# A change to a kernel

A Trainium2 kernel in raw Bass. Each change is traced through the code before it is run; then its result is given, and at the end why.

## The inputs

From the reference program:

~~~python
kernel_name = 'mk_lm_tower_d1_tok_ids256_r4_ffdf00'
~~~

The reference program's inputs, by name, type and shape:

~~~text
x: int32 [2, 2048]
mask_BS_i0_1: int32 [2, 2048]
itok_BS_0_299: int32 [2, 2048]
L0_tok_skill_w: float32 [21]
L0_tok_skill_b: float32 [21]
L0_tok_att_w: float32 [21]
L0_tok_att_b: float32 [21]
L0_tok_mast_w: float32 [22]
L0_tok_mast_b: float32 [22]
L0_tok_proj_w: float32 [64, 64]
L0_tok_proj_b: float32 [64]
L0_attn_W_in: float32 [256, 64]
L0_attn_conv_w: float32 [128, 128]
L0_attn_conv_b: float32 [128]
L0_attn_x_proj_w: float32 [2, 48, 128]
L0_attn_dt_w: float32 [2, 128, 16]
L0_attn_dt_b: float32 [2, 128]
L0_attn_A_logs: float32 [256, 16]
L0_attn_Ds: float32 [256]
L0_attn_ln_w: float32 [128]
L0_attn_ln_b: float32 [128]
L0_attn_W_out: float32 [64, 128]
L0_ffn_route_id: int32 [64]
L0_ffn_Wi: float32 [128, 64]
L0_ffn_bi: float32 [128]
L0_ffn_Wr: float32 [2, 16, 128, 128]
L0_ffn_br: float32 [2, 16, 128]
L0_ffn_Ws: float32 [2, 1, 128, 128]
L0_ffn_bs: float32 [2, 1, 128]
L0_ffn_Wo: float32 [64, 128]
L0_ffn_bo: float32 [64]
~~~

## The kernel

This version passes the check below. Parts that the changes do not touch are left out, as marked.

~~~python
from contextlib import ExitStack
import concourse.bass as bass
from concourse import mybir
F32 = mybir.dt.float32
BF16 = mybir.dt.bfloat16
I32 = mybir.dt.int32
U16 = mybir.dt.uint16
ALU = mybir.AluOpType
ACT = mybir.ActivationFunctionType
AX = mybir.AxisListType
ds = bass.ds
B, L = 2, 2048
NSK = 75
E = 64
DI = 128
K = 2
N = 16
R = 16
HID = 128
NX = 16
NL = 2
NR = 64
TG = B * L // NR
T = B * L
NC = T // 128
CB = L // 128
CH = 1024
HC = 512
SL = 256
NSEG = B * K * (L // CH)
UN = 4
IT = N // UN
NF = 4
FR = 3 * 3 * NF
BR = 96
BCR = 112
EPS = 1e-5
BIG = 1e17
Q = T // HC
GQ = HC // TG
CF = {}
# ... lines 42 to 46 left out
CFW = _at
CBF = {"tri": (0, 128), "ind": (128, 128 + CB * CB), "ident": (128 + CB * CB, 256 + CB * CB)}
CBW = 256 + CB * CB
CHN = ["conv_b", "dt_b0", "dt_b1", "d0", "d1", "ln_w", "ln_b", "bi", "bo"]
def segment(s):
    b, r = divmod(s, 4)
    return b, (0, 0, 1, 1)[r], (0, 1, 1, 0)[r]
def bass_lm_tower(nc, tok, consts, constb, cmask, chan, tokm, projt, wint, convt, xbc, xdt, dtw, alog, wout, wit, ws, wo,
                  wr, brb, route, routeb, wsum, out):
    with ExitStack() as ctx:
        def sb(name, shape, dt=F32):
            return ctx.enter_context(nc.sbuf_tensor(name, shape, dt))
        def sem(name):
            return ctx.enter_context(nc.semaphore(name))
        ps = ctx.enter_context(nc.psum_tensor("ps", [128, 8, 512], F32))
# ... lines 62 to 92 left out
        ysv = sb("ysv", [DI, CH])
# ... lines 94 to 111 left out
        GC = 3 * 128
# ... lines 113 to 120 left out
        dl = sb("dl", [DI, 2, CH])
        du = sb("du", [DI, 2, CH])
        pr = sb("pr", [BCR, 2, CH], BF16)
        xe = sb("xe", [DI, CH])
        xl = sb("xl", [DI, CH])
        xh = sb("xh", [BCR, CH], BF16)
        xr = sb("xr", [BCR, CH])
        xm = sb("xm", [BCR, CH], BF16)
# ... lines 129 to 158 left out
        x_ready, x_exp, x_hi, x_min, x_rest, x_ln, x_mid, x_parts, x_delta, x_du = (sem(n) for n in (
            "x_ready", "x_exp", "x_hi", "x_min", "x_rest", "x_ln", "x_mid", "x_parts", "x_delta", "x_du"))
        b_ready, b_copied, c_ready, a_ready, mul_done, scan_done = (sem(n) for n in (
            "b_ready", "b_copied", "c_ready", "a_ready", "mul_done", "scan_done"))
        carry_saved, p_done, sum_done, y_taken = (sem(n) for n in (
            "carry_saved", "p_done", "sum_done", "y_taken"))
# ... lines 165 to 170 left out
        out_stored = [sem(f"out_stored{p}") for p in range(2)]
        def con(name, rows=128):
            a, b_ = CF[name]
            return cf[0:rows, a:b_]
        def chn(name, rows=128):
            i = CHN.index(name)
            return ch[0:rows, i:i + 1]
        def cb_view(ap):
            return ap.rearrange("p (b c) -> p c b", b=B)
        def prepared(s, it):
            return it if s == 0 else 2 + (s - 1) * IT + it
        def slice_at(s, it):
            b, k, c = segment(s)
            return b * L + c * CH + (it * SL if k == 0 else it * -SL + (IT - 1) * SL)
        def phys(k, h):
            return h if k == 0 else 1 - h
        def cbn(name, rows=128):
            a, b_ = CBF[name]
            return cbf[0:rows, a:b_]
        def is_first(it):
            return isinstance(it, int)
        def opt_ge(eng, s, v, ok):
            if ok:
                eng.wait_ge(s, v)
        def snapped(eng, v):
            return v if isinstance(v, int) else eng.snap(v)
        block = ctx.enter_context(nc.Block())
        @block.sync
        def _(sp):
            sp.dma_start(tk[:], tok).then_inc(s_tok, 16)
            sp.dma_start(cf[:], consts).then_inc(s_con, 16)
            sp.dma_start(cbf[:], constb.bitcast(BF16)).then_inc(s_cb, 16)
            sp.dma_start(cm[:], cmask.bitcast(BF16)).then_inc(s_cm, 16)
            sp.dma_start(si[:], ws).then_inc(s_si, 16)
            sp.dma_start(wall, wr.rearrange("x i l j -> i x l j")).then_inc(s_wall, 16)
            for dst, src in ((al, alog), (wou, wout), (wi_, wit), (wo_, wo), (br, brb), (rtb, routeb), (rt, route)):
                sp.dma_start(dst[:], src).then_inc(s_late, 16)
            sp.wait_ge(si_ready, 1)
            sp.wait_ge(wall_summed, 1)
            sp.dma_start(wsum[0:NX].rearrange("x i l j -> i x l j"), wall).then_inc(wsum_stored, 16)
            sp.dma_start(wsum[NX], si[:]).then_inc(wsum_stored, 16)
            def experts(q):
                for g in range(GQ):
                    e = sp.value_load(slot[0:1, ds(q * GQ + g, 1)], min_val=0, max_val=NX)
                    sp.dma_start(we[:, g, :, :], wsum[ds(e, 1)].rearrange("o i l j -> i (o l) j")
                                 ).then_inc(we_loaded[0], 16)
            sp.wait_ge(route_step, 5)
            sp.wait_ge(wsum_stored, 32)
            experts(0)
            with sp.Fori(0, Q // 2 - 1) as qq:
                sp.wait_ge(q_l1, 2 * qq + 1)
                experts(2 * qq + 2)
                for p in range(2):
                    sp.wait_ge(q_out, 2 * qq + p + 1)
                    sp.dma_start(out[:, ds((2 * qq + p) * HC, HC)], ot[0:E, p, :]).then_inc(out_stored[p], 16)
            for q in (Q - 2, Q - 1):
                sp.wait_ge(q_out, q + 1)
                sp.dma_start(out[:, q * HC:(q + 1) * HC], ot[0:E, q % 2, :]).then_inc(out_stored[q % 2], 16)
            for p in range(2):
                sp.wait_ge(out_stored[p], 16 * Q // 2)
        @block.gpsimd
        def _(pool):
            pool.wait_ge(s_cm, 16)
            pool.tensor_copy(cmf[:], cm[:]).then_inc(cmf_ready, 1)
            pool.wait_ge(s_con, 16)
            pool.wait_ge(si_ready, 1)
            pool.wait_ge(s_wall, 16)
            pool.tensor_tensor(wall, wall, si[:].unsqueeze(1).to_broadcast([HID, NX, NL, HID]), ALU.add
                               ).then_inc(wall_summed, 1)
            pool.tensor_copy(selb[:], con("sel").unsqueeze(2).to_broadcast([128, 2 * N, 128])).then_inc(sel_ready, 1)
            pool.wait_ge(route_step, 5)
            pool.wait_ge(wsum_stored, 32)
            def experts(q):
                for g in range(GQ):
                    e = pool.value_load(slot[0:1, ds(q * GQ + g, 1)], min_val=0, max_val=NX)
                    pool.dma_start(we[:, GQ + g, :, :], wsum[ds(e, 1)].rearrange("o i l j -> i (o l) j")
                                   ).then_inc(we_loaded[1], 16)
            experts(1)
            def product(s, it, j):
                st = s * N + it * UN + j
                pool.wait_ge(b_copied, 2 * st + 2)
                pool.tensor_tensor(bv[:, j, :], bv[:, j, :], du[:, s % 2, :], ALU.mult).then_inc(mul_done, 1)
            for s in range(NSEG):
                pool.wait_ge(x_du, prepared(s + 1, 0))
                for j in range(UN):
                    product(s, 0, j)
                with pool.Fori(1, IT) as it:
                    for j in range(UN):
                        product(s, it, j)
            with pool.Fori(0, Q // 2 - 1) as qq:
                pool.wait_ge(q_l1, 2 * qq + 2)
                experts(2 * qq + 3)
        @block.scalar
        def _(act):
            for dst, src in ((tm, tokm), (pt, projt), (win, wint), (cvt, convt), (xb, xbc), (xd, xdt), (dw, dtw),
                             (ch, chan)):
                act.dma_start(dst[:], src).then_inc(s_w, 16)
            act.preload_act_table_set("natural_log_exp_and_others")
            act.wait_ge(set1, 1)
            act.activation(w2[:], ps[0:E, 7, 0:FR], ACT.Copy).then_inc(set1_sb, 1)
            act.activation(wdt[:], ps[:, 6, 256:512].rearrange("p (k d) -> p k d", k=K), ACT.Copy).then_inc(set1_sb, 1)
            act.wait_ge(set2, 1)
            act.activation(gx[:], ps[:, 5, 0:FR], ACT.Copy).then_inc(set2_sb, 1)
            act.wait_ge(gram_ready, 1)
            act.activation(gram[:], ps[:, 4, 0:NF * NF], ACT.Copy).then_inc(gram_sb, 1)
            act.wait_ge(s_late, 16 * 7)
            act.activation(na[:], al[:], ACT.Exp).then_inc(exp_a, 1)
            act.wait_ge(exp_a, 1)
            act.activation(na[:], na[:], ACT.Copy, scale=-1.0).then_inc(neg_a, 1)
            act.wait_ge(tot_ready, 2)
            act.activation(tot[:], ps[0:CB, 0, 0:B * NSK], ACT.Copy).then_inc(tot_sb, 1)
            act.activation(totr[:], ps[0:CB, 0, 256:256 + B * NSK], ACT.Copy).then_inc(tot_sb, 1)
            act.wait_ge(ss_ready, 4)
            act.activation(ss[:, 2, :], ss[:, 1, :], ACT.Ln).then_inc(rstd_ready, 1)
            act.wait_ge(rstd_ready, 1)
            act.activation(ss[:, 0, :], ss[:, 2, :], ACT.Exp, scale=-0.5).then_inc(rstd_ready, 1)
            for i in range(2):
                act.wait_ge(fts_ready, i + 1)
                act.activation(f36[:, 1, i * 1024:(i + 1) * 1024], ps[0:FR, i, :].bitcast(BF16), ACT.Copy
                               ).then_inc(fts_act, 1)
            for w, (dst, bias) in enumerate(((u, chn("conv_b")), (z, 0.0))):
                if w == 1:
                    act.wait_ge(wsum_stored, 32)
                with act.Fori(0, B) as b:
                    for i in range(4):
                        act.wait_ge(xz_ready, w * Q + b * 4 + i + 1)
                        act.activation(dst[:, ds(b * L + i * HC, HC)], ps[:, 4 + i, :], ACT.Silu, bias=bias
                                       ).then_inc(xz_done, 1)
            act.preload_act_table_set("natural_log_exp_and_others")
            def prep_exp(s, it, t0, width, bank, bc, o):
                _, k, _ = segment(s)
                act.wait_ge(x_ready, prepared(s, it) + 1)
                act.activation(xe[:, o:o + width], bank[:, :], ACT.Exp, bias=chn(f"dt_b{k}")).then_inc(x_exp, 1)
                act.activation(xh[:, o:o + width], bc, ACT.Copy).then_inc(x_hi, 1)
            def prep_ln(s, it, width, o):
                act.wait_ge(x_min, prepared(s, it) + 1)
                act.activation(xl[:, o:o + width], xe[:, o:o + width], ACT.Ln, bias=1.0).then_inc(x_ln, 1)
                act.wait_ge(x_rest, prepared(s, it) + 1)
                act.activation(xm[:, o:o + width], xr[:, o:o + width], ACT.Copy).then_inc(x_mid, 1)
            for i in range(2):
                prep_exp(0, i, i * HC, HC, ps[:, 1 + 2 * i, :], ps[0:BCR, 2 * i, :], i * HC)
            for i in range(2):
                prep_ln(0, i, HC, i * HC)
            def copy_b(s, n, j, h):
                s, n = (s + 1, n - N) if is_first(n) and n >= N else (s, n)
                g = 2 * (s * N + n) + h
                t = phys(segment(s)[1], h) * HC
                act.wait_ge(b_ready, g + 1)
                act.activation(bv[:, j, t:t + HC], ps[:, 7, :], ACT.Copy).then_inc(b_copied, 1)
            def state(s, n, j, ahead):
                _, k, _ = segment(s)
                for h in range(2):
                    g = 2 * (s * N + n) + h
                    t = phys(k, h) * HC
                    opt_ge(act, scan_done, g - 1, not (s == 0 and is_first(n) and n == 0))
                    if ahead:
                        copy_b(s, n + 2, (j + 2) % UN, h)
                    act.activation(ps[:, 2 + h, :], dl[:, s % 2, t:t + HC], ACT.Exp,
                                   scale=na[:, ds(k * N + n, 1)]).then_inc(a_ready, 1)
            def turn(s, it):
                for j in range(UN):
                    if j == 1 and s + 1 < NSEG:
                        prep_exp(s + 1, it, None, SL, ps[:, 6, SL:2 * SL], ps[0:BCR, 6, 0:SL], 0)
                    state(s, it * UN + j, j, not (s == NSEG - 1 and is_first(it) and it == IT - 1 and j >= 2))
                    if j == 1 and s + 1 < NSEG:
                        prep_ln(s + 1, it, SL, 0)
            act.wait_ge(neg_a, 1)
            act.wait_ge(x_delta, 2)
            for n in range(2):
                for h in range(2):
                    copy_b(0, n, n, h)
            for s in range(NSEG):
                act.wait_ge(x_delta, prepared(s + 1, 0))
                turn(s, 0)
                with act.Fori(1, IT - 1) as it:
                    turn(s, it)
                turn(s, IT - 1)
            def last(q, p):
                a, b_, c_, d = (4 * p + i for i in range(4))
                def s1():
                    act.activation(sq[:, p, :], u[:, ds(q * HC, HC)], ACT.Square).then_inc(q_sq, 1)
                def s2():
                    act.wait_ge(q_var, q + 1)
                    act.activation(rs[:, p, :], ps[:, b_, :], ACT.Ln, bias=eps[:, 0:1]).then_inc(q_ln, 1)
                def s3():
                    act.wait_ge(q_ln, q + 1)
                    act.activation(rs[:, p, :], rs[:, p, :], ACT.Exp, scale=-0.5).then_inc(q_rs, 1)
                def s4():
                    act.wait_ge(q_o, q + 1)
                    act.activation(h1[0:E, p, :], ps[0:E, c_, :], ACT.Copy).then_inc(q_h1, 1)
                def s5():
                    act.wait_ge(q_o, q + 1)
                    act.activation(sq[E:128, p, :], ps[E:128, c_, :], ACT.Square).then_inc(q_sq2, 1)
                def s6():
                    act.wait_ge(q_var2, q + 1)
                    act.activation(rs[E:128, p, :], ps[E:128, b_, :], ACT.Ln, bias=eps[E:128, 0:1]).then_inc(q_ln2, 1)
                def s7():
                    act.wait_ge(q_ln2, q + 1)
                    act.activation(rs[E:128, p, :], rs[E:128, p, :], ACT.Exp, scale=-0.5).then_inc(q_rs2, 1)
                def s8():
                    act.wait_ge(q_w, q + 1)
                    act.activation(fa[:, p, :], ps[:, a, :], ACT.Relu, bias=chn("bi")).then_inc(q_f0, 1)
                def s9():
                    act.wait_ge(q_l0, q + 1)
                    act.activation(fb[:, p, :], ps[:, c_, :], ACT.Relu).then_inc(q_f1, 1)
                def s10():
                    act.wait_ge(q_l1, q + 1)
                    act.activation(fa[:, p, :], ps[:, d, :], ACT.Relu).then_inc(q_f2, 1)
                return (s1, s2, s3, s5, s4, s6, s7, s8, s9, s10)
            act.wait_ge(y_taken, 6)
            with act.Fori(0, Q // 2) as qq:
                both = [last(2 * qq + p, p) for p in range(2)]
# ... lines 383 to 386 left out
        def _(dve):
# ... lines 388 to 396 left out
            dve.wait_ge(onehot, 1)
            dve.tensor_tensor(ohq, oh, rv, ALU.mult).then_inc(onehot_r, 1)
            dve.wait_ge(s_si, 16)
            dve.tensor_tensor(si[:], si[:], con("ident").unsqueeze(1).to_broadcast([HID, NL, HID]), ALU.add
                              ).then_inc(si_ready, 1)
            dve.wait_ge(s_w, 16 * 8)
            dve.tensor_reduce(pmean[0:E + 1, 0:1], pt[:, 0:E], AX.X, ALU.add).then_inc(proj_c, 1)
            dve.wait_ge(proj_c, 1)
            dve.tensor_scalar(pmean[0:E + 1, 1:2], pmean[0:E + 1, 0:1], -1.0 / E, None, ALU.mult).then_inc(proj_c, 1)
            dve.wait_ge(proj_c, 2)
            dve.tensor_scalar(pt[:, E:2 * E], pt[:, 0:E], pmean[0:E + 1, 1:2], None, ALU.add).then_inc(proj_c, 1)
            dve.tensor_scalar(val[:, 0, :], tf[:, 0, :], 0.0, None, ALU.is_ge).then_inc(feat, 1)
            dve.wait_ge(feat, 1)
            dve.scalar_tensor_tensor(ft[:, 3, :], tf[:, 0, :], float(NSK), val[:, 0, :], ALU.is_lt, ALU.mult
                                     ).then_inc(feat, 1)
            dve.wait_ge(feat, 2)
            dve.tensor_tensor(ft[:, 0, :], tf[:, 0, :], ft[:, 3, :], ALU.mult).then_inc(feat, 1)
            dve.wait_ge(set1_sb, 1)
            dve.tensor_tensor(wpair[:], w2[:, 0:NF].unsqueeze(2).to_broadcast([E, NF, NF]),
                              w2[:, 0:NF].unsqueeze(1).to_broadcast([E, NF, NF]), ALU.mult).then_inc(pair_ready, 1)
            gp = ps[0:FR, 7, 0:GC]
            dve.wait_ge(set3, 1)
# ... lines 419 to 427 left out
            for w in range(2):
# ... lines 429 to 435 left out
                if w == 0:
                    dve.wait_ge(cum_used, 6)
                    dve.tensor_reduce(cb_view(ft[:, 1, :]), prod[:, 0], AX.X, ALU.add).then_inc(feat, 1)
                    dve.wait_ge(feat, 4)
                    dve.tensor_scalar(val[:, 0, :], ft[:, 1, :], 1.0, None, ALU.max).then_inc(feat, 1)
                    dve.wait_ge(feat, 5)
                    dve.reciprocal(val[:, 1, :], val[:, 0, :]).then_inc(feat, 1)
            dve.wait_ge(cum_used, 12)
            dve.tensor_reduce(cb_view(val[:, 2, :]), prod[:, 1], AX.X, ALU.add).then_inc(feat, 1)
            dve.wait_ge(feat, 7)
            dve.tensor_tensor(ft[:, 2, :], val[:, 2, :], val[:, 1, :], ALU.mult).then_inc(feat, 1)
            dve.wait_ge(feat, 8)
            dve.tensor_tensor(outer[:].rearrange("p (f g) c -> p f g c", f=NF),
                              ft.unsqueeze(2).to_broadcast([128, NF, NF, NC]),
                              ft.unsqueeze(1).to_broadcast([128, NF, NF, NC]), ALU.mult).then_inc(ss_ready, 1)
            dve.wait_ge(ss_ready, 1)
            dve.wait_ge(gram_sb, 1)
            dve.tensor_tensor(outg[:], outer[:], gram[:].unsqueeze(2).to_broadcast([128, NF * NF, NC]), ALU.mult
                              ).then_inc(ss_ready, 1)
            dve.wait_ge(ss_ready, 2)
            dve.tensor_reduce(ss[:, 0, :], outg[:].rearrange("p f c -> p c f"), AX.X, ALU.add).then_inc(ss_ready, 1)
            dve.wait_ge(ss_ready, 3)
            dve.tensor_scalar(ss[:, 1, :], ss[:, 0, :], 0.0, EPS, ALU.max, ALU.add).then_inc(ss_ready, 1)
            def in_parts(v, t0):
                fv = f2[:, v, :].rearrange("p (f c) -> p c f", f=NF)
                rv = rest[:, v, :].rearrange("p (f c) -> p c f", f=NF)
                def thrice(ap):
                    return ap.unsqueeze(2).to_broadcast([128, NC, 3, NF])
                dve.tensor_copy(parts[:, v, :, 0], thrice(fv)).then_inc(part_step, 1)
                dve.wait_ge(part_step, t0 + 1)
                dve.tensor_tensor(rv, fv, parts[:, v, :, 0, 0], ALU.subtract).then_inc(part_step, 1)
                dve.wait_ge(part_step, t0 + 2)
                dve.tensor_copy(parts[:, v, :, 1], thrice(rv)).then_inc(part_step, 1)
                dve.wait_ge(part_step, t0 + 3)
                dve.tensor_tensor(parts[:, v, :, 2], thrice(rv), parts[:, v, :, 1], ALU.subtract
                                  ).then_inc(part_step, 1)
# ... lines 472 to 482 left out
            dve.wait_ge(s_late, 16 * 7)
            dve.tensor_tensor(dsum[:], chn("d0"), chn("d1"), ALU.add).then_inc(dsum_ready, 1)
            dve.wait_ge(dsum_ready, 1)
            dve.tensor_scalar(dcen[:], con("cen128"), dsum[:, 0:1], None, ALU.mult).then_inc(dcen_ready, 1)
            dve.tensor_reduce(pmean[:, 2:3], wou[:, 0:E], AX.X, ALU.add).then_inc(wou_step, 1)
            dve.wait_ge(wou_step, 1)
            dve.tensor_scalar(pmean[:, 3:4], pmean[:, 2:3], -1.0 / E, None, ALU.mult).then_inc(wou_step, 1)
            dve.wait_ge(wou_step, 2)
            dve.tensor_scalar(wou[:, E:2 * E], wou[:, 0:E], pmean[:, 3:4], None, ALU.add).then_inc(wou_step, 1)
            dve.tensor_copy(brh[:], br[:]).then_inc(bias_step, 1)
            dve.wait_ge(bias_step, 1)
# ... lines 494 to 497 left out
            dve.wait_ge(bias_step, 3)
            dve.scalar_tensor_tensor(brp[:], brh[:], con("mbr", BR)[:, 1:2], brr[:], ALU.mult, ALU.add
                                     ).then_inc(bias_step, 1)
            dve.tensor_scalar(ohr[:], rtb[:], con("eid", BR)[:, 0:1], con("eid", BR)[:, 1:2], ALU.is_equal, ALU.max
                              ).then_inc(bias_step, 1)
            dve.tensor_copy(rtw[:, 0, :], rt[:]).then_inc(route_step, 1)
            dve.wait_ge(route_step, 1)
            dve.tensor_scalar(rtw[:, 1, :], rtw[:, 0, :], 0.0, None, ALU.is_ge).then_inc(route_step, 1)
            dve.wait_ge(route_step, 2)
            dve.scalar_tensor_tensor(rtw[:, 2, :], rtw[:, 0, :], float(NX), rtw[:, 1, :], ALU.is_lt, ALU.mult
                                     ).then_inc(route_step, 1)
            dve.wait_ge(route_step, 3)
            dve.scalar_tensor_tensor(rtw[:, 3, :], rtw[:, 0, :], -float(NX), rtw[:, 2, :], ALU.add, ALU.mult
                                     ).then_inc(route_step, 1)
            dve.wait_ge(route_step, 4)
            dve.tensor_scalar(slot[:], rtw[:, 3, :], float(NX), None, ALU.add).then_inc(route_step, 1)
            def prep_a(s, it, width, bc, o):
                t = prepared(s, it)
                dve.wait_ge(x_exp, t + 1)
                dve.tensor_scalar(xe[:, o:o + width], xe[:, o:o + width], BIG, None, ALU.min).then_inc(x_min, 1)
                dve.wait_ge(x_hi, t + 1)
                dve.scalar_tensor_tensor(xr[:, o:o + width], xh[:, o:o + width], con("mbc", BCR)[:, 0:1], bc,
                                         ALU.mult, ALU.add).then_inc(x_rest, 1)
            def prep_b(s, it, width, bank, o, u_ap, r_ap):
                b, k, c = segment(s)
                t = prepared(s, it)
                dve.wait_ge(x_mid, t + 1)
                dve.wait_ge(x_rest, t + 1)
                dve.scalar_tensor_tensor(r_ap(pr), xm[:, o:o + width], con("mbc", BCR)[:, 1:2], xr[:, o:o + width],
                                         ALU.mult, ALU.add).then_inc(x_parts, 1)
                dve.wait_ge(x_ln, t + 1)
                dve.scalar_tensor_tensor(r_ap(dl), bank, chn(f"dt_b{k}"), xl[:, o:o + width], ALU.add, ALU.max
                                         ).then_inc(x_delta, 1)
                dve.wait_ge(x_delta, t + 1)
                dve.tensor_tensor(r_ap(du), r_ap(dl), u_ap, ALU.mult).then_inc(x_du, 1)
            for i in range(2):
                prep_a(0, i, HC, ps[0:BCR, 2 * i, :], i * HC)
            for i in range(2):
                prep_b(0, i, HC, ps[:, 1 + 2 * i, :], i * HC, u[:, i * HC:(i + 1) * HC],
                       lambda x: x[:, 0, i * HC:(i + 1) * HC])
            def product(s, n, j, h, first):
                st = s * N + n
                g = 2 * st + h
                t = phys(segment(s)[1], h) * HC
                dve.wait_ge(scan_done, g + 1)
                dve.wait_ge(c_ready, g + 1)
                if h == 0:
                    opt_ge(dve, sum_done, st - UN + 1, not first)
                dve.tensor_tensor(pv[:, j, t:t + HC], ps[:, 4 + h, :], hv[:, j % 2, t:t + HC], ALU.mult
                                  ).then_inc(p_done, 1)
            def state(s, n, j):
                b, k, c = segment(s)
                start = s % 2 == 0
                st = s * N + n
                first = s == 0 and is_first(n) and n < UN
                def way(ap):
                    return ap if k == 0 else ap[:, ::-1]
                for h in range(2):
                    g = 2 * st + h
                    t = phys(k, h) * HC
                    if h == 0:
                        opt_ge(dve, p_done, 2 * st - 2, not (s == 0 and is_first(n) and n < 2))
                        dve.wait_ge(mul_done, st + 1)
                        initial = 0.0 if start else carry[:, ds(n, 1)]
                    else:
                        e = phys(k, 0) * HC + (HC - 1 if k == 0 else 0)
                        initial = hv[:, j % 2, e:e + 1]
                        dve.wait_ge(scan_done, g)
                    dve.wait_ge(a_ready, g + 1)
                    dve.tensor_tensor_scan(way(hv[:, j % 2, t:t + HC]), way(ps[:, 2 + h, :]),
                                           way(bv[:, j, t:t + HC]), initial, ALU.mult, ALU.add).then_inc(scan_done, 1)
                    if h == 1:
                        product(s, n, j, 0, first)
                    elif is_first(n) and n == 0:
                        if s > 0:
                            product(s - 1, N - 1, UN - 1, 1, False)
                    else:
                        product(s, n - 1, (j - 1) % UN, 1, first)
                if start:
                    e = CH - 1 if k == 0 else 0
                    dve.wait_ge(scan_done, 2 * st + 2)
                    dve.tensor_copy(carry[:, ds(n, 1)], hv[:, j % 2, e:e + 1]).then_inc(carry_saved, 1)
            def take_y(s):
                b, k, c = segment(s)
                y = ps[:, 0:2, :].rearrange("p w t -> p (w t)")
                uc = u[:, b * L + c * CH:b * L + (c + 1) * CH]
                dve.wait_ge(sum_done, N * (s + 1))
                if s % 4 == 0:
                    ins = dve.tensor_copy(ysv[:], y)
                elif s % 4 == 2:
                    ins = dve.tensor_copy(uc, y)
                else:
                    ins = dve.tensor_tensor(uc, ysv[:], y, ALU.add)
                ins.then_inc(y_taken, 1)
            def turn(s, it):
                nx = s + 1
                if nx < NSEG:
                    nb, nk, nc_ = segment(nx)
                    local = snapped(dve, it * SL if nk == 0 else it * -SL + (IT - 1) * SL)
                for j in range(UN):
                    state(s, it * UN + j, j)
                    if is_first(it) and it == 0 and j == 1 and s > 0 and (s - 1) % 4 != 1:
                        take_y(s - 1)
                    if j == 0 and nx < NSEG:
                        prep_a(nx, it, SL, ps[0:BCR, 6, 0:SL], 0)
                    if j == 1 and nx < NSEG:
                        prep_b(nx, it, SL, ps[:, 6, SL:2 * SL], 0,
                               u[:, ds(nb * L + nc_ * CH + local, SL)], lambda x: x[:, nx % 2, ds(local, SL)])
            for s in range(NSEG):
                turn(s, 0)
                with dve.Fori(1, IT) as it:
                    turn(s, it)
            product(NSEG - 1, N - 1, UN - 1, 1, False)
            take_y(NSEG - 1)
            def last(qq, p):
                q = 2 * qq + p
                a, b_, c_, d = (4 * p + i for i in range(4))
                def s1():
                    dve.wait_ge(q_rs, q + 1)
                    dve.scalar_tensor_tensor(tt[:, p, :], u[:, ds(q * HC, HC)], chn("ln_w"), rs[:, p, :],
                                             ALU.mult, ALU.mult
                                             ).then_inc(q_t1, 1)
                def s2():
                    dve.wait_ge(q_t1, q + 1)
                    dve.scalar_tensor_tensor(tt[:, p, :], tt[:, p, :], chn("ln_b"), z[:, ds(q * HC, HC)],
                                             ALU.add, ALU.mult).then_inc(q_t, 1)
                def s3():
                    dve.wait_ge(q_rs2, q + 1)
                    dve.tensor_tensor(hn[E:128, p, :], ps[E:128, c_, :], rs[E:128, p, :], ALU.mult).then_inc(q_hn, 1)
                def s4():
                    dve.wait_ge(q_wo, q + 1)
                    opt_ge(dve, out_stored[p], 16 * qq, not isinstance(qq, int))
                    dve.scalar_tensor_tensor(ot[0:E, p, :], ps[0:E, b_, :], chn("bo", E), h1[0:E, p, :],
                                             ALU.add, ALU.add).then_inc(q_out, 1)
                return (s1, s2, s3, s4)
            both = [last(0, p) for p in range(2)]
# ... lines 634 to 642 left out
        def _(pe):
# ... lines 644 to 656 left out
            pe.wait_ge(set1_sb, 1)
            pe.matmul(ps[:, 5, 0:FR], win[:, 0:DI], w2[:], start=True, stop=True).then_inc(set2, 1)
            pe.matmul(ps[0:FR, 7, 0:128], tm[:], pt[:], start=True, stop=True)
            pe.matmul(ps[0:FR, 7, 128 + DI:128 + 2 * DI], w2[:], win[:, DI:2 * DI], start=True, stop=True)
            pe.wait_ge(set2_sb, 1)
            pe.matmul(ps[0:FR, 7, 128:128 + DI], gx[:], cvt[:], start=True, stop=True).then_inc(set3, 1)
            pe.wait_ge(pair_ready, 1)
            pe.matmul(ps[:, 4, 0:NF * NF], con("one64", E), wpair[:].rearrange("p f g -> p (f g)"),
                      start=True, stop=True).then_inc(gram_ready, 1)
            pe.wait_ge(onehot_r, 1)
            for i in range(CB):
# ... lines 668 to 685 left out
            def parts_t(v):
                for i in range(NC):
                    m = pe.transpose(ps[0:FR, i // 8, :].bitcast(BF16)[:, i % 8 * 128:(i % 8 + 1) * 128],
                                     parts[:, v, i].rearrange("p i j f -> p (i j f)"), cbn("ident"))
                    if i % 8 == 7:
                        m.then_inc(fts_ready, 1)
# ... lines 692 to 711 left out
            parts_t(0)
            def prep(s, u_ap, bc, dt):
                k = segment(s)[1]
                pe.matmul(bc, xb[:, k, :], u_ap, start=True, stop=True)
                pe.matmul(dt, wdt[:, k, :], u_ap, start=True, stop=True).then_inc(x_ready, 1)
            pe.wait_ge(fts_dve, 6)
            pe.wait_ge(xz_done, 2)
            for i in range(2):
                prep(0, u[:, i * HC:(i + 1) * HC], ps[0:BCR, 2 * i, :], ps[:, 1 + 2 * i, :])
            xz(1)
            def spread(s, n, h, bank, which, ready):
                s, n = (s + 1, n - N) if is_first(n) and n >= N else (s, n)
                k = segment(s)[1]
                t = phys(k, h) * HC
                pe.matmul(ps[:, bank, :], selb[0:BCR, ds(which * N + n, 1), :].rearrange("p o d -> p (o d)"),
                          pr[:, s % 2, t:t + HC], start=True, stop=True).then_inc(ready, 1)
            def spread_c(s, n, h):
                g = 2 * (s * N + n) + h
                opt_ge(pe, p_done, g - 1, not (s == 0 and is_first(n) and n == 0))
                spread(s, n, h, 4 + h, 1, c_ready)
            def add_up(s, n, j, w, start, stop=False):
                st = s * N + n
                if w == 0:
                    pe.wait_ge(p_done, 2 * st + 2)
                m = pe.matmul(ps[:, w, :], con("cen128"), pv[:, j, w * HC:(w + 1) * HC], start=start, stop=stop)
                if w == 1:
                    m.then_inc(sum_done, 1)
            def begin_y(s):
                b, k, c = segment(s)
                opt_ge(pe, y_taken, (0, 1, 0, 2)[s % 4] + 3 * (s // 4), s > 0)
                if k == 0:
                    for w in range(2):
                        t = b * L + c * CH + w * HC
                        pe.matmul(ps[:, w, :], dcen[:], u[:, t:t + HC], start=True, stop=False)
            def turn(s, it):
                nx = s + 1
                for j in range(UN):
                    n = it * UN + j
                    if j == 0 and nx < NSEG:
                        nb, nk, nc_ = segment(nx)
                        local = snapped(pe, it * SL if nk == 0 else it * -SL + (IT - 1) * SL)
                        pe.wait_ge(x_delta, prepared(nx, it))
                        prep(nx, u[:, ds(nb * L + nc_ * CH + local, SL)], ps[0:BCR, 6, 0:SL], ps[:, 6, SL:2 * SL])
                    ahead = not (s == NSEG - 1 and is_first(it) and it == IT - 1 and j >= 2)
                    for h in range(2):
                        g = 2 * (s * N + n) + h
                        if ahead:
                            if is_first(n) and n + 2 == N and h == 0:
                                pe.wait_ge(x_parts, prepared(s + 2, 0))
                            pe.wait_ge(b_copied, g + 4)
                            spread(s, n + 2, h, 7, 0, b_ready)
                        if not is_first(it) or it > 0:
                            add_up(s, n - 3, (j + 1) % UN, h, False)
                        elif j == 3:
                            if h == 0 and s % 4 != 2:
                                begin_y(s)
                            add_up(s, 0, 0, h, s % 4 == 3)
                        elif s > 0:
                            add_up(s - 1, N - 3 + j, 1 + j, h, False, j == 2 and (s - 1) % 4 != 1)
                        if h == 1:
                            spread_c(s, n, 0)
                        elif not is_first(n) or n > 0:
                            spread_c(s, n - 1, 1)
                        elif s > 0:
                            spread_c(s - 1, N - 1, 1)
            pe.wait_ge(sel_ready, 1)
            pe.wait_ge(x_parts, 2)
            pe.wait_ge(x_delta, 2)
            pe.wait_ge(xz_done, 2 * Q)
            pe.wait_ge(dcen_ready, 1)
            for g in range(4):
                opt_ge(pe, b_copied, g, g > 0)
                spread(0, g // 2, g % 2, 7, 0, b_ready)
            for s in range(NSEG):
                turn(s, 0)
                with pe.Fori(1, IT - 1) as it:
                    turn(s, it)
                turn(s, IT - 1)
            spread_c(NSEG - 1, N - 1, 1)
# ... lines 791 to 793 left out
            def last(qq, p):
                q = 2 * qq + p
                a, b_, c_, d = (4 * p + i for i in range(4))
                def s2():
                    pe.wait_ge(q_sq, q + 1)
                    if not isinstance(qq, int) or q >= 2:
                        pe.wait_ge(q_out, q - 1)
                    pe.matmul(ps[:, b_, :], con("one128"), sq[:, p, :], start=True, stop=True).then_inc(q_var, 1)
                def s3():
                    pe.wait_ge(q_t, q + 1)
                    pe.matmul(ps[:, c_, :], wou[:], tt[:, p, :], start=True, stop=False)
                    pe.matmul(ps[:, c_, :], g36[:, 0:128], f36[:, 0, ds(q * HC, HC)], start=False, stop=True
                              ).then_inc(q_o, 1)
                def s5():
                    pe.wait_ge(q_sq2, q + 1)
                    pe.matmul(ps[:, b_, :], con("one64")[E:128, :], sq[E:128, p, :], start=True, stop=True
                              ).then_inc(q_var2, 1)
                def s6():
                    pe.wait_ge(q_hn, q + 1)
                    pe.matmul(ps[:, a, :], wi_[E:128, :], hn[E:128, p, :], start=True, stop=True).then_inc(q_w, 1)
                def layer(l, src, bank, ready, done):
                    def f():
                        pe.wait_ge(ready, q + 1)
                        if l == 0:
                            pe.wait_ge(we_loaded[p], 16 * GQ * (qq + 1))
                        pe.matmul(ps[:, bank, :].rearrange("p (g t) -> p g t", t=TG), brp[:, l * HID:(l + 1) * HID],
                                  ohr[:, ds(q * GQ, GQ)].unsqueeze(2).to_broadcast([BR, GQ, TG]),
                                  start=True, stop=False)
                        for g in range(GQ):
                            m = pe.matmul(ps[:, bank, g * TG:(g + 1) * TG], we[:, p * GQ + g, l, :],
                                          src[:, p, g * TG:(g + 1) * TG], start=False, stop=(g == GQ - 1))
                        m.then_inc(done, 1)
                    return f
                def s9():
                    pe.wait_ge(q_f2, q + 1)
                    pe.matmul(ps[:, b_, :], wo_[:], fa[:, p, :], start=True, stop=True).then_inc(q_wo, 1)
                return (s2, s3, s5, s6, layer(0, fa, c_, q_f0, q_l0), layer(1, fb, d, q_f1, q_l1), s9)
            pe.wait_ge(bias_step, 5)
# ... lines 832 to 841 left out
def constants():
    import numpy as np
    cf = np.zeros((128, CFW), np.float32)
    def put(name, a):
        cf[:a.shape[0], CF[name][0]:CF[name][0] + a.shape[1]] = a
# ... lines 847 to 853 left out
    put("iota", np.tile(np.arange(NSK, dtype=np.float32), (128, 1)))
    def part_masks(part):
        return np.stack([-1.0 * (part >= 1), -1.0 * (part >= 2)], 1).astype(np.float32)
# ... lines 857 to 863 left out
    put("indf", np.tile(np.eye(CB, dtype=np.float32).reshape(1, -1), (128, 1)))
# ... lines 865 to 874 left out
def kernel(**inputs):
# ... lines 876 to 883 left out
    def toks(v):
        return v.reshape(B, CB, 128).transpose(2, 0, 1).reshape(128, NC)
    def col(v):
        return np.concatenate([v, np.zeros(128 - v.shape[0], f32)])
# ... lines 888 to 900 left out
    arrays = {
# ... lines 902 to 905 left out
        "tokm": np.tile(m, (1, FR // NF)),
# ... lines 907 to 911 left out
        "wr": f["Wr"].transpose(1, 3, 0, 2), "brb": np.tile(np.pad(bb, ((0, 31 - NX), (0, 0))), (3, 1)), "route": route, "routeb": np.tile(route, (BR, 1)),
# ... lines 913 to 915 left out
    args = [nc.dram_tensor(n, v.shape, mybir.dt.from_np(v.dtype), kind="ExternalInput").ap()
            for n, v in arrays.items()]
    args.append(nc.dram_tensor("wsum", (NX + 1, HID, NL, HID), F32, kind="Internal").ap())
    args.append(nc.dram_tensor("h_t", (E, T), F32, kind="ExternalOutput").ap())
# ... lines 920 to 923 left out
~~~

## The check

Each version is built for the chip and then run in the instruction-level simulator with its race detector on. The run must end, and the outputs must be finite and agree with the reference within bounds. A version can fail by a data race, a semaphore race, a deadlock, NaN or inf, wrong values, a read of memory that it has not written, or a refusal by the build. The simulator fills memory that was never written with NaN and refuses most reads of bytes that still belong to an earlier tile.

## Change 1, to the kernel above

~~~diff
--- before.py
+++ after.py
@@ -194,6 +194,14 @@
                 eng.wait_ge(s, v)
         def snapped(eng, v):
             return v if isinstance(v, int) else eng.snap(v)
+        def prep_parts(eng, s, it, width, o, local):
+            eng.wait_ge(x_mid, prepared(s, it) + 1)
+            eng.tensor_tensor(pr[:, s % 2, ds(local, width)], xm[:, o:o + width], xr[:, o:o + width], ALU.add
+                              ).then_inc(x_parts, 1)
+        def prep_du(eng, s, it, width, local, t0):
+            eng.wait_ge(x_delta, prepared(s, it) + 1)
+            eng.tensor_tensor(du[:, s % 2, ds(local, width)], dl[:, s % 2, ds(local, width)], u[:, ds(t0, width)],
+                              ALU.mult).then_inc(x_du, 1)
         block = ctx.enter_context(nc.Block())
         @block.sync
         def _(sp):
@@ -250,13 +258,23 @@
                 st = s * N + it * UN + j
                 pool.wait_ge(b_copied, 2 * st + 2)
                 pool.tensor_tensor(bv[:, j, :], bv[:, j, :], du[:, s % 2, :], ALU.mult).then_inc(mul_done, 1)
+            def turn(s, it):
+                nx = s + 1
+                if nx < NSEG:
+                    nb, nk, nc_ = segment(nx)
+                    local = snapped(pool, it * SL if nk == 0 else it * -SL + (IT - 1) * SL)
+                for j in range(UN):
+                    product(s, it, j)
+                    if j == 1 and nx < NSEG:
+                        prep_parts(pool, nx, it, SL, 0, local)
+                    if j == 2 and nx < NSEG:
+                        prep_du(pool, nx, it, SL, local, nb * L + nc_ * CH + local)
             for s in range(NSEG):
-                pool.wait_ge(x_du, prepared(s + 1, 0))
-                for j in range(UN):
-                    product(s, 0, j)
+                if s == 0:
+                    pool.wait_ge(x_du, 2)
+                turn(s, 0)
                 with pool.Fori(1, IT) as it:
-                    for j in range(UN):
-                        product(s, it, j)
+                    turn(s, it)
             with pool.Fori(0, Q // 2 - 1) as qq:
                 pool.wait_ge(q_l1, 2 * qq + 2)
                 experts(2 * qq + 3)
@@ -301,12 +319,13 @@
                 _, k, _ = segment(s)
                 act.wait_ge(x_ready, prepared(s, it) + 1)
                 act.activation(xe[:, o:o + width], bank[:, :], ACT.Exp, bias=chn(f"dt_b{k}")).then_inc(x_exp, 1)
-                act.activation(xh[:, o:o + width], bc, ACT.Copy).then_inc(x_hi, 1)
+                act.activation(xh[:, o:o + width], bc, ACT.Identity, scale=con("mbc", BCR)[:, 0:1]).then_inc(x_hi, 1)
             def prep_ln(s, it, width, o):
                 act.wait_ge(x_min, prepared(s, it) + 1)
                 act.activation(xl[:, o:o + width], xe[:, o:o + width], ACT.Ln, bias=1.0).then_inc(x_ln, 1)
                 act.wait_ge(x_rest, prepared(s, it) + 1)
-                act.activation(xm[:, o:o + width], xr[:, o:o + width], ACT.Copy).then_inc(x_mid, 1)
+                act.activation(xm[:, o:o + width], xr[:, o:o + width], ACT.Identity, scale=con("mbc", BCR)[:, 1:2]
+                               ).then_inc(x_mid, 1)
             for i in range(2):
                 prep_exp(0, i, i * HC, HC, ps[:, 1 + 2 * i, :], ps[0:BCR, 2 * i, :], i * HC)
             for i in range(2):
@@ -327,13 +346,20 @@
                         copy_b(s, n + 2, (j + 2) % UN, h)
                     act.activation(ps[:, 2 + h, :], dl[:, s % 2, t:t + HC], ACT.Exp,
                                    scale=na[:, ds(k * N + n, 1)]).then_inc(a_ready, 1)
+            def take_y(s):
+                b, k, c = segment(s)
+                act.wait_ge(sum_done, N * (s + 1))
+                act.activation(ysv[:] if s % 4 == 0 else u[:, b * L + c * CH:b * L + (c + 1) * CH],
+                               ps[:, 0:2, :].rearrange("p w t -> p (w t)"), ACT.Copy).then_inc(y_taken, 1)
             def turn(s, it):
                 for j in range(UN):
-                    if j == 1 and s + 1 < NSEG:
+                    if j == 0 and s + 1 < NSEG:
                         prep_exp(s + 1, it, None, SL, ps[:, 6, SL:2 * SL], ps[0:BCR, 6, 0:SL], 0)
                     state(s, it * UN + j, j, not (s == NSEG - 1 and is_first(it) and it == IT - 1 and j >= 2))
-                    if j == 1 and s + 1 < NSEG:
+                    if j == 0 and s + 1 < NSEG:
                         prep_ln(s + 1, it, SL, 0)
+                    if is_first(it) and it == 0 and j == 1 and s > 0 and (s - 1) % 4 != 1:
+                        take_y(s - 1)
             act.wait_ge(neg_a, 1)
             act.wait_ge(x_delta, 2)
             for n in range(2):
@@ -345,6 +371,7 @@
                 with act.Fori(1, IT - 1) as it:
                     turn(s, it)
                 turn(s, IT - 1)
+            take_y(NSEG - 1)
             def last(q, p):
                 a, b_, c_, d = (4 * p + i for i in range(4))
                 def s1():
@@ -516,25 +543,18 @@
                 dve.wait_ge(x_exp, t + 1)
                 dve.tensor_scalar(xe[:, o:o + width], xe[:, o:o + width], BIG, None, ALU.min).then_inc(x_min, 1)
                 dve.wait_ge(x_hi, t + 1)
-                dve.scalar_tensor_tensor(xr[:, o:o + width], xh[:, o:o + width], con("mbc", BCR)[:, 0:1], bc,
-                                         ALU.mult, ALU.add).then_inc(x_rest, 1)
-            def prep_b(s, it, width, bank, o, u_ap, r_ap):
-                b, k, c = segment(s)
-                t = prepared(s, it)
-                dve.wait_ge(x_mid, t + 1)
-                dve.wait_ge(x_rest, t + 1)
-                dve.scalar_tensor_tensor(r_ap(pr), xm[:, o:o + width], con("mbc", BCR)[:, 1:2], xr[:, o:o + width],
-                                         ALU.mult, ALU.add).then_inc(x_parts, 1)
-                dve.wait_ge(x_ln, t + 1)
-                dve.scalar_tensor_tensor(r_ap(dl), bank, chn(f"dt_b{k}"), xl[:, o:o + width], ALU.add, ALU.max
+                dve.tensor_tensor(xr[:, o:o + width], xh[:, o:o + width], bc, ALU.add).then_inc(x_rest, 1)
+            def prep_b(s, it, width, bank, o, dst):
+                k = segment(s)[1]
+                dve.wait_ge(x_ln, prepared(s, it) + 1)
+                dve.scalar_tensor_tensor(dst, bank, chn(f"dt_b{k}"), xl[:, o:o + width], ALU.add, ALU.max
                                          ).then_inc(x_delta, 1)
-                dve.wait_ge(x_delta, t + 1)
-                dve.tensor_tensor(r_ap(du), r_ap(dl), u_ap, ALU.mult).then_inc(x_du, 1)
             for i in range(2):
                 prep_a(0, i, HC, ps[0:BCR, 2 * i, :], i * HC)
             for i in range(2):
-                prep_b(0, i, HC, ps[:, 1 + 2 * i, :], i * HC, u[:, i * HC:(i + 1) * HC],
-                       lambda x: x[:, 0, i * HC:(i + 1) * HC])
+                prep_b(0, i, HC, ps[:, 1 + 2 * i, :], i * HC, dl[:, 0, i * HC:(i + 1) * HC])
+                prep_parts(dve, 0, i, HC, i * HC, i * HC)
+                prep_du(dve, 0, i, HC, i * HC, i * HC)
             def product(s, n, j, h, first):
                 st = s * N + n
                 g = 2 * st + h
@@ -577,38 +597,22 @@
                     e = CH - 1 if k == 0 else 0
                     dve.wait_ge(scan_done, 2 * st + 2)
                     dve.tensor_copy(carry[:, ds(n, 1)], hv[:, j % 2, e:e + 1]).then_inc(carry_saved, 1)
-            def take_y(s):
-                b, k, c = segment(s)
-                y = ps[:, 0:2, :].rearrange("p w t -> p (w t)")
-                uc = u[:, b * L + c * CH:b * L + (c + 1) * CH]
-                dve.wait_ge(sum_done, N * (s + 1))
-                if s % 4 == 0:
-                    ins = dve.tensor_copy(ysv[:], y)
-                elif s % 4 == 2:
-                    ins = dve.tensor_copy(uc, y)
-                else:
-                    ins = dve.tensor_tensor(uc, ysv[:], y, ALU.add)
-                ins.then_inc(y_taken, 1)
             def turn(s, it):
                 nx = s + 1
                 if nx < NSEG:
-                    nb, nk, nc_ = segment(nx)
+                    nk = segment(nx)[1]
                     local = snapped(dve, it * SL if nk == 0 else it * -SL + (IT - 1) * SL)
                 for j in range(UN):
-                    state(s, it * UN + j, j)
-                    if is_first(it) and it == 0 and j == 1 and s > 0 and (s - 1) % 4 != 1:
-                        take_y(s - 1)
                     if j == 0 and nx < NSEG:
                         prep_a(nx, it, SL, ps[0:BCR, 6, 0:SL], 0)
-                    if j == 1 and nx < NSEG:
-                        prep_b(nx, it, SL, ps[:, 6, SL:2 * SL], 0,
-                               u[:, ds(nb * L + nc_ * CH + local, SL)], lambda x: x[:, nx % 2, ds(local, SL)])
+                    state(s, it * UN + j, j)
+                    if j == 0 and nx < NSEG:
+                        prep_b(nx, it, SL, ps[:, 6, SL:2 * SL], 0, dl[:, nx % 2, ds(local, SL)])
             for s in range(NSEG):
                 turn(s, 0)
                 with dve.Fori(1, IT) as it:
                     turn(s, it)
             product(NSEG - 1, N - 1, UN - 1, 1, False)
-            take_y(NSEG - 1)
             def last(qq, p):
                 q = 2 * qq + p
                 a, b_, c_, d = (4 * p + i for i in range(4))
@@ -739,10 +743,12 @@
             def begin_y(s):
                 b, k, c = segment(s)
                 opt_ge(pe, y_taken, (0, 1, 0, 2)[s % 4] + 3 * (s // 4), s > 0)
-                if k == 0:
-                    for w in range(2):
-                        t = b * L + c * CH + w * HC
+                for w in range(2):
+                    t = b * L + c * CH + w * HC
+                    if k == 0:
                         pe.matmul(ps[:, w, :], dcen[:], u[:, t:t + HC], start=True, stop=False)
+                    else:
+                        pe.matmul(ps[:, w, :], con("ident"), ysv[:, w * HC:(w + 1) * HC], start=True, stop=False)
             def turn(s, it):
                 nx = s + 1
                 for j in range(UN):
@@ -765,7 +771,7 @@
                         elif j == 3:
                             if h == 0 and s % 4 != 2:
                                 begin_y(s)
-                            add_up(s, 0, 0, h, s % 4 == 3)
+                            add_up(s, 0, 0, h, False)
                         elif s > 0:
                             add_up(s - 1, N - 3 + j, 1 + j, h, False, j == 2 and (s - 1) % 4 != 1)
                         if h == 1:
~~~

### Trace

1. The hunks in order.
 - New helpers `prep_parts` (xm, xr to pr, `x_parts`) and `prep_du` (dl, u to du, `x_du`).
 - Pool: `turn` interleaves products with both helpers; `wait_ge(x_du, prepared(s + 1, 0))` shrinks to one wait of 2 at s=0.
 - Scalar: xh and xm become Identity with a `mbc` scale; `prep_exp`/`prep_ln` move to j=0; `take_y` arrives (ps banks 0,1 to ysv or u, `y_taken`).
 - Vector: xr becomes a plain add; `prep_b` keeps only dl; `take_y` leaves; `prep_a` moves ahead of the j=0 state.
 - Tensor: `begin_y` adds identity times ysv for k=1; `add_up(s, 0, ...)` no longer starts a group.

2. Arithmetic and operands. xr is now (mbc0*bc rounded into xh) + bc, and pr is (mbc1*xr rounded into xm) + xr. The mask entries are 0 or -1, so rounding commutes with them and the values match the old form. Scalar reads PSUM, and the `mbc` scale is a per-partition [112,1] column. Pool touches only xm, xr, pr, dl, u, du and bv, all in SBUF. `con("ident")` is already used by the vector code for `si`. These are legal and written.

3. Is the accumulation into banks 0 and 1 still right? `segment` gives k=0,c=0; k=0,c=1; k=1,c=1; k=1,c=0 for s%4 = 0..3. For s%4=2 there is no `begin_y`, so it continues the group of s%4=1. For s%4=3, `begin_y` starts with ident times ysv, and the following matmul accumulates. `y_taken` before s=3 must be 2, from segments 0 and 2. The old ysv + y is reproduced.

4. Can vector overwrite xr while Pool still reads it? The next `prep_a` follows the vector state for j=3, which waits `mul_done` for j=3. Pool issues that product after `prep_parts` at j=1, and each core works through its own share in order. xm is rewritten only after the next `x_rest`. Both close on `mul_done`.

5. Does Pool overwrite pr while tensor still reads the old half? At s, the last reader of pr[(s+1)%2] is `spread_c(s - 1, N - 1, 1)`, at j=0,h=0. Pool waits `x_mid`, which scalar reaches after state(s,0), whose h=1 `copy_b` needs `b_ready` from the spread at j=0,h=1. That spread is issued after `spread_c`, and the Trainium skill's TensorE page says matmuls complete in program order. This closes.

6. Are du and dl ordered? Pool's `prep_du` waits `x_delta`, produced by vector after state j=0. The new product(s+1,0,0) reads the last du slice, written by Pool two instructions earlier, with no `x_du` wait. Its `b_copied` wait is met by scalar's state(s,14), gated by scans only through n=13, so no semaphore covers that slice. The access is on the same partitions, and the Trainium skill's GPSIMD page describes each core as starting instruction N+1 after finishing its own share of N, with the stale-read hazard lying between different cores. It remains a lesser doubt about the detector.

7. Can the moved `take_y` block scalar? Scalar runs `act.wait_ge(sum_done, N * (s + 1))` for the old segment, placed after `state(s, 1)` of the new one. For new segment 1 it is `take_y(0)`, waiting `sum_done` ≥ 16.
 - In segment 0, `add_up` covers n=0 at it=0,j=3 and then n-3 for n=4..15, that is 1..12: 13 increments.
 - In segment 1, j=0 adds n=13 and j=1 adds n=14: 15.
 - The 16th is `add_up(0, 15, 3, w=1)`, at j=2, h=1 on the tensor queue.

8. What does tensor need before that matmul? In the same h iteration, ahead of it, stands `pe.wait_ge(b_copied, g + 4)`. With s=1, n=2, h=1: g = 2*(16+2)+1 = 37, so the wait is for `b_copied` ≥ 41. `ahead` is true there.

9. How many copies has scalar made on reaching `take_y(0)`? The opening loop makes 4. Segment 0 makes two for each of n=0..15, giving 36. In segment 1, state(1,0) copies n=2 (37, 38) and state(1,1) copies n=3 (39, 40). The count is 40. The 41st is `copy_b(1, 4, 0, 0)` inside state(1,2), h=0, which stands after `take_y(0)` on the scalar stream. All `b_copied` increments come from scalar's `copy_b`.

10. Does anything loosen the cycle? At j=2,h=0 tensor needs 40, which is available, and issues `add_up` for w=0 only; `sum_done` is incremented only when w == 1. At h=1 it stops on 41 with `sum_done` at 15. Scalar stops on 16 with `b_copied` at 40. Neither queue can step past its wait. The old code had vector do `take_y`: scalar's state(1,2), h=0 needed `scan_done` ≥ 35, and vector had completed 36 scans by then, so the 41st copy went through. The move closes a loop that was open.

11. Does the run get as far as segment 1? Through segment 0, `prep_exp` at j=0 waits only for tensor's `prep`, which waits for the previous `x_delta`. Vector's `prep_a` then follows `x_exp` and `x_hi`, and Pool's parts follow `x_mid`. At n=3,h=1 tensor needs `b_copied` ≥ 11, and scalar supplies the 11th at state(0,3), h=0. The end-of-segment wait `x_parts` ≥ 6 is met after Pool's it=3, j=1. Segment 0 completes.

12. Weighing. The scalar–tensor loop is certain on every schedule: 15 sums against 16, and 40 copies against 41, at the first segment boundary. The du read in step 6 is only a possible report, and a program-ordered one. The forecast is a hang.

Verdict before the run: it deadlocks (chance of passing: 3 in 100).

### Result

The version failed with a data race.

~~~text
RaceCondition: Single-core race (core 0)
READ(du) without proper synchronization with prior op WRITE(du) which is Pool instruction #39, but this READ is only synchronized with Pool instructions through #37.
Prior Instruction I-553 :  PL TensorTensor out=[dt.float32@du_set:R[Pool_tmp_560][[2048, 128], [1, 256]]] in=[dt.float32@dl_set:R[Pool_tmp_556][[2048, 128], [1, 256]], dt.float32@u_set:R[Pool_tmp_558][[4096, 128], [1, 256]]] op=AluOpType.mult  update:S[x_du]++1
Current Instruction I-573 :  PL TensorTensor wait:S[b_copied]>=34 out=[dt.float32@big_set:[[10752, 128], [1, 1024]]] in=[dt.float32@big_set:[[10752, 128], [1, 1024]], dt.float32@du_set+1024:[[2048, 128], [1, 1024]]] op=AluOpType.mult  update:S[mul_done]++1
~~~

## Trying a fix

Step 6 names it: WRITE(du) #39 is segment 0's last `prep_du`; the READ is `product(1, 0, 0)`, whose `b_copied` wait of 34 reaches only #37. Each segment needs its `x_du` count. Steps 7 to 10 prove a second fault, cured by moving `take_y` after `state(s, 2)`.

~~~diff
--- before.py
+++ after.py
@@ -271,6 +271,5 @@
                         prep_du(pool, nx, it, SL, local, nb * L + nc_ * CH + local)
             for s in range(NSEG):
-                if s == 0:
-                    pool.wait_ge(x_du, 2)
+                pool.wait_ge(x_du, prepared(s + 1, 0))
                 turn(s, 0)
                 with pool.Fori(1, IT) as it:
@@ -359,5 +358,5 @@
                     if j == 0 and s + 1 < NSEG:
                         prep_ln(s + 1, it, SL, 0)
-                    if is_first(it) and it == 0 and j == 1 and s > 0 and (s - 1) % 4 != 1:
+                    if is_first(it) and it == 0 and j == 2 and s > 0 and (s - 1) % 4 != 1:
                         take_y(s - 1)
             act.wait_ge(neg_a, 1)
~~~

At segment 1 Pool waits for `x_du` of 6, including its last du write, and all six increments precede that wait. Scalar makes copies 41 and 42 before `take_y(0)`, so tensor reaches the 16th sum; `begin_y(1)` at j=3 still waits for `y_taken`, and the spread scalar needs next stands before it. The remaining risk is an ordering later than segment 0 that the first report hid, or the identity product's rounding. Chance of passing: 82 in 100.

The patched version passed the check.

The run confirms that no race or hang is left under the check; the patched version was not run on a chip. The patch cures both faults. The `x_du` wait keeps product and helper work on Pool, but Pool must see its last `prep_du` finish before each new segment. `take_y` stays on scalar, one state later, nearer to `begin_y`. Neither hunk was run alone, so the deadlock cure rests on the recount.

## Why change 1 failed

The deciding rule comes from the message: the detector wants synchronization between a write and a later read even when both run on Pool, and queue order does not count. Before the change vector wrote `du`, and Pool waited at every segment for `x_du` to reach `prepared(s + 1, 0)`. The change kept that wait only at s=0, while the writes moved onto Pool.

The second fault has its own rule: a queue cannot pass an unmet wait, so two queues that each hold the other's next increment behind a wait never move. Vector's `take_y` protected these lines before, because scalar stayed free to make the next copy.

For the chip, likely only the checker objects to the `du` read: both instructions work on the same 128 partitions from `du`'s start, so each core reads its own bytes, and the Trainium skill's GPSIMD page states the stale-read hazard for partitions that a different core wrote. No chip run shows this.

The trace in hindsight. Step 6 found the exact pair and the missing wait, then set it aside as a lesser doubt on the strength of the same-partition argument. That argument concerns the chip; the check has its own rule. The removal of the per-segment `x_du` wait should have raised the weight.

Step 12 ranked the two faults wrongly. The race stands at Pool's first product of segment 1, whose copies scalar makes in `state(0, 14)`. The hang comes only after `state(1, 1)`.

Steps 7 to 10 hold: 40 copies against 41, 15 sums against 16. That deadlock follows from the code but was never seen in a run, since the race stopped the version first. The patched version removes it by placing `take_y` after `state(1, 2)`, and it passed.

To carry over. When work moves onto the Pool queue and a per-segment completion wait goes with it, check that each later read on that queue is still ordered after the write by semaphore waits, directly on the writer's count or through a chain over other engines, or by an explicit drain, since this race detector does not accept queue order. Then rank two faults by which instruction runs first.
